# Softmax-weighted neighbourhood layer, then a spline and SiLU convolution

A Trainium2 kernel in Tile, and a series of changes to it. Each change is traced through the code, then its result is given.

`layer0` walks strips of `SW` columns: TensorE forms logits in `lg`, ScalarE exponentiates them, Pool multiplies them by `u`, VectorE sums numerator and denominator into `nd`, and Pool subtracts the negated quotient from `xc`, which is stored to `x1s`. `layer1` reads `x1s` back in units of `RU` rows, builds spline features in `ring` and SiLU values in the three rotating `sl` tiles, and accumulates both through TensorE into `yp`. The pools of `layer1` reuse the SBUF bytes of the closed pools of `layer0`, so their first writes wait for earlier tiles to be released. `in_order` chains the instructions of each engine, `marks` lets the head of `layer1` start beside the tail of `layer0`, and `behind` adds single edges between the two. A flag computed before the layers chooses between an arm without and an arm with a subtracted maximum.

## The inputs

The reference program's inputs, by name, type and shape:

~~~text
x: float32 [4, 16, 256, 256]
L0_conv_conv_w: float32 [400, 16, 3, 3]
L0_conv_conv_b: float32 [400]
L1_conv_base_weight: float32 [16, 16, 9, 9]
L1_conv_spline_weight: float32 [16, 16, 9, 9, 8]
L1_conv_spline_scaler: float32 [16, 16, 9, 9]
L1_conv_bias_weight: float32 [16]
~~~

## The kernel

This version passes the check below. Parts that the changes do not touch are left out, as marked.

~~~python
from contextlib import ExitStack
from functools import partial
from itertools import chain
import concourse.bass as bass
import concourse.tile as tile
from concourse import mybir
from concourse._compat import with_exitstack
from concourse.hw_specs import get_activation_tables
from concourse.masks import make_identity
F32 = mybir.dt.float32
F32R = mybir.dt.float32r
AF = mybir.ActivationFunctionType
ALU = mybir.AluOpType
AX = mybir.AxisListType
PSUM = bass.MemoryType.PSUM
DRAM = bass.MemoryType.DRAM
@with_exitstack
def conv_preact_kernel(
    ctx: ExitStack,
    tc: tile.TileContext,
    x: bass.AP,
    conv_wt: bass.AP,
# ... lines 23 to 29 left out
):
    nc = tc.nc
    B, C, H, W = x.shape
    G = 8
    GC = C // G
    P = 128
    NH = H // P
    K = 5
    KK = K * K
    NL = C * KK
    PAD = K // 2
    HP = H + 2 * PAD
    NS = 8
    EPS = 1e-5
    SW = 32
    NST = W // SW
    SP = SW + 2 * PAD
    CI = 8
    CX = 128
    JG = 4
    LAG = 1
    RP = P + 2
    CT = (W + 2) * RP
    QC = 4
    QW = W // (P // QC)
    QG = 4
    RT = 2
    NT = P // (RT * C)
    RD = RT + 2
    RU = 16
    NU = H // RU
    SROWS = (0, 1, 3, 2)
    LAG1 = 2
    const = ctx.enter_context(tc.tile_pool(name="const", bufs=1))
    dram = ctx.enter_context(tc.tile_pool(name="dram", bufs=1, space=DRAM))
    hs = [dram.tile([NST, HP, C, SP], F32, name=f"hs{b}") for b in range(B)]
    hst = [[dram.tile([C, CT], F32, name=f"hst{b}_{h}") for h in range(NH)] for b in range(B)]
    hsl = [[dram.tile([C, 2, CT], F32, name=f"hsl{b}_{h}") for h in range(NH)] for b in range(B)]
    CP = H * W + 1024
    x1s = [dram.tile([C, CP], F32, name=f"x1s{b}") for b in range(B)]
    ones = const.tile([P, P], F32, name="ones")
    nc.vector.memset(ones, 1.0 / P)
    mhalf = const.tile([P, G], F32, name="mhalf")
    nc.vector.memset(mhalf, -0.5)
    ub = const.tile([P, 1], F32, name="ub")
    ubrow = const.tile([1, C, NS], F32, name="ubrow")
    for s in range(NS):
        nc.vector.memset(ubrow[:, :, s : s + 1], 3.5 - s)
    ident = const.tile([P, P], F32, name="ident")
    make_identity(nc, ident)
    sel = const.tile([C, C, NS], F32, name="sel")
    nc.vector.tensor_copy(sel, ident[0:C, 0:C].unsqueeze(2).to_broadcast([C, C, NS]))
    onec = const.tile([P, 1], F32, name="onec")
    nc.vector.memset(onec, 1.0)
    flag = const.tile([1, 1], mybir.dt.int32, name="flag")
    gsel_sb = const.tile([P, G], F32, name="gsel_sb")
    nc.sync.dma_start(gsel_sb, gsel)
    bias_sb = const.tile([P, 1], F32, name="bias_sb")
    nc.sync.dma_start(bias_sb[0 : 6 * C], bias_w)
    nc.sync.dma_start(bias_sb[6 * C : P], bias_w[0 : P - 6 * C])
    wm = const.tile([P, K, C, K], F32, name="wm")
    KT = 6 * C + 1
    wn = const.tile([KT, K, C, K], F32R, name="wn")
    wt = const.tile([P, RD, 3, RT, C], F32, name="wt")
    nc.gpsimd.memset(wt, 0.0)
    ws = const.tile([P, 3, RT, C], F32, name="ws")
# ... lines 96 to 99 left out
    edge = const.tile([P, 5], F32, name="edge")
    stat1 = ctx.enter_context(tc.tile_pool(name="stat1", bufs=1))
    NK = NH * W // CX
    st1 = [const.tile([P, 2, G, NK], F32, name=f"st1_{b}") for b in range(B)]
    def group_stats(pool, psum, st, name):
        mv = pool.tile([P, G, 2], F32, name=f"mv_{name}", tag="mv")
        for g in range(G):
            nc.vector.bn_aggr(mv[:, g, :], st[:, g].rearrange("p n s -> p (n s)"))
        mps = psum.tile([P, G], F32, name=f"mps_{name}", tag="qp")
        nc.tensor.matmul(mps, lhsT=ones, rhs=mv[:, :, 0], start=True, stop=True)
        mean = pool.tile([P, G], F32, name=f"mean_{name}", tag="mean")
        nc.vector.tensor_copy(mean, mps)
        d = pool.tile([P, G], F32, name=f"d_{name}", tag="d")
# ... lines 113 to 115 left out
        vps = psum.tile([P, G], F32, name=f"vps_{name}", tag="qp")
        nc.tensor.matmul(vps, lhsT=ones, rhs=d, start=True, stop=True)
        var = pool.tile([P, G], F32, name=f"var_{name}", tag="var")
        nc.vector.tensor_scalar(var, vps, EPS, None, ALU.add)
        rstd = pool.tile([P, G], F32, name=f"rstd_{name}", tag="rstd")
        nc.gpsimd.tensor_tensor(rstd, var, mhalf, ALU.pow)
        return mean, rstd
    def minus_r(r1, t):
        nc.vector.tensor_scalar(r1, t, 1.0, 1.0, ALU.min, ALU.subtract)
    def spline(f, t, r1, s2, s1, given=False):
        nc.scalar.activation(s2, t, AF.Square, bias=2.0, scale=-1.0)
        if not given:
            nc.scalar.activation(r1, t, AF.Relu, bias=1.0, scale=-1.0)
        nc.scalar.activation(s1, r1, AF.Square, scale=2.0)
        nc.vector.scalar_tensor_tensor(s2, t, 2.0, s2, ALU.subtract, ALU.mult)
        nc.vector.tensor_mul(s1, s1, r1)
        nc.vector.scalar_tensor_tensor(
            f, s2, 0.0, s1, ALU.min, ALU.subtract if given else ALU.add
        )
    def scales(b, psum):
        def small(n, name):
            return stat1.tile([P, n], F32, name=f"{name}_{b}", tag=f"{name}{b % 2}")
        sums, d, mz, p = small(2 * G, "sums"), small(G, "d"), small(G, "mz"), small(G, "p")
        q = stat1.tile([P, 6], F32, name=f"q_{b}", tag=f"q{b}")
# ... lines 140 to 172 left out
    nrm = [const.tile([P, 2, G], F32, name=f"nrm{b}") for b in range(B)]
    nrz = [const.tile([P, 2, G], F32, name=f"nrz{b}") for b in range(B)]
    NIM = 3
    def norm_tiles(prep):
        xps = [prep.tile([P, QC, W + 2 * PAD], F32, name=f"xp{h}", bufs=1) for h in range(NH)]
        tts, his, los = [
            [prep.tile([P, NH, QG, RP], d, name=f"{v}{n}", bufs=1) for n in range(2)]
# ... lines 180 to 184 left out
        for t in (*tts, *his, *los):
            t = t if t.dtype == F32 else t.bitcast(F32)
            nc.gpsimd.memset(t[:, 0, :, 0:1], 0.0)
            nc.gpsimd.memset(t[:, NH - 1, :, RP - 1 :], 0.0)
        return prep, xps, tts, his, los
    zero = const.tile([PAD * C, max(RP, NST * SP)], F32, name="zero")
    nc.vector.memset(zero, 0.0)
    zpad = const.tile([P, QC, PAD], F32, name="zpad")
# ... lines 193 to 208 left out
    def normalize(b, ptr, tiles, held=None, copier=None):
# ... lines 210 to 212 left out
        def move():
            for f in [f for i, f in moves if i <= 0]:
                f()
            moves[:] = [(i - 1, f) for i, f in moves if i > 0]
        def load(q, h):
            if held is None and q < C // QC:
                nc.sync.dma_start(
                    xps[h][:, :, PAD : PAD + W],
                    x[b, q * QC : (q + 1) * QC, h * P : (h + 1) * P, :].rearrange(
                        "c p w -> p c w"),
                )
        def put_rows(q, h, hsp):
            r0 = PAD + h * P
            nc.sync.dma_start(
                hs[b][:, r0 : r0 + P, q * QC : (q + 1) * QC, :].rearrange(
                    "s r c w -> r s (c w)"),
                hsp.rearrange("p s c w -> p s (c w)"),
            )
# ... lines 231 to 245 left out
        def border(t):
            nc.scalar.copy(t[:, 1, :, 0:1], t[:, 0, :, P : P + 1])
            nc.scalar.copy(t[:, 0, :, RP - 1 :], t[:, 1, :, 1:2])
        hts = {}
        def rows(q):
            for h in range(NH):
                xp = xps[h] if held is None else held[h][:, q * QC : (q + 1) * QC]
                hsp = prep.tile([P, NST, QC, SP], F32, name=f"hsp{b}_{q}_{h}", tag="hsp")
                ht = prep.tile([P, QW, W // QW, QC], F32, name=f"ht{b}_{q}_{h}", tag=f"ht{h}")
                hts[q, h] = ht
                for k in range(QC // GC):
# ... lines 257 to 267 left out
                    if k == QC // GC - 1:
                        nc.scalar.copy(hsp[:, 0, :, 0:PAD], zpad)
                        nc.scalar.copy(hsp[:, NST - 1, :, PAD + SW :], zpad)
                        moves.append((4, partial(put_rows, q, h, hsp)))
                    yield
                    nc.scalar.activation(
# ... lines 274 to 277 left out
                    if k == QC // GC - 1:
                        moves.append((4, partial(load, q + 1, h)))
                    yield
        def columns(q, n, h):
            tp = ptr.tile([P, QG, P], F32, name=f"tp{b}_{q}_{n}_{h}", tag="tp")
            def copy(t, to):
                to(t[:, h, :, 1 : 1 + P], tp)
                if h == 0:
                    to(t[:, 1, :, 0:1], tp[:, :, P - 1 :])
                else:
                    to(t[:, 0, :, RP - 1 :], tp[:, :, 0:1])
# ... lines 289 to 299 left out
            if h == NH - 1:
                moves.append((5, partial(border, los[n])))
                moves.append((9, partial(put_columns, q, n)))
            yield
            yield
# ... lines 305 to 308 left out
        yield
        for _ in rows(0):
            move()
            yield
        for q in range(C // QC):
            ahead = rows(q + 1) if q + 1 < C // QC else iter(())
            for n in range(QW // QG):
                for h in range(NH):
                    for k, _ in enumerate(columns(q, n, h)):
                        if k % 3 == 2:
                            next(ahead, None)
                        move()
                        yield
# ... lines 322 to 327 left out
    with tc.tile_pool(name="prep0", bufs=2) as prep, tc.tile_pool(
        name="pre", bufs=1
    ) as pre, tc.tile_pool(
        name="xin", bufs=3
    ) as xin, tc.tile_pool(name="stat", bufs=2) as stat, tc.tile_pool(
        name="pstat", bufs=1, space=PSUM
    ) as pstat, tc.tile_pool(name="ptr0", bufs=3, space=PSUM) as ptr0:
        tiles = norm_tiles(prep)
        held = [pre.tile([P, C, W + 2 * PAD], F32, name=f"held{h}") for h in range(NH)]
        def load_x(n):
            b, h = divmod(n, NH)
            if b == 0:
                t = held[h][:, :, PAD : PAD + W]
                nc.gpsimd.memset(held[h][:, :, 0:PAD], 0.0)
                nc.gpsimd.memset(held[h][:, :, PAD + W :], 0.0)
            else:
                t = xin.tile([P, C, W], F32, name=f"xin_{n}", tag="xin")
            nc.sync.dma_start(t, x[b, :, h * P : (h + 1) * P, :].rearrange("c p w -> p c w"))
            return t
        loaded = [load_x(n) for n in range(5)]
        wr = pre.tile([P, NL], F32, name="wr")
# ... lines 349 to 353 left out
        wnr = pre.tile([KT, NL], F32, name="wnr")
# ... lines 355 to 364 left out
        sw = pre.tile([P, 3, 9, nm], F32, name="sw")
        ss = pre.tile([P, 3, 9, nm], F32, name="ss")
# ... lines 367 to 375 left out
        bw = pre.tile([nm, 9, nm], F32, name="bw")
        nc.gpsimd.dma_start(bw, base_w)
        ups = pstat.tile([P, 1], F32, name="ups", tag="hps")
# ... lines 379 to 384 left out
        wps = pstat.tile([1, NL], F32, name="wps", tag="wps")
        def prepare0():
            def places(t):
                return t.rearrange("p (c m d) -> p m c d", c=C, m=K)
            wp = pre.tile([KT, K, C, K], F32, name="wp")
            for m in range(K):
                nc.gpsimd.tensor_copy(wm[:, m], places(wr)[:, m])
                nc.gpsimd.tensor_copy(wp[:, m], places(wnr)[:, m])
            whi = pre.tile([KT, K, C, K], F32R, name="whi")
# ... lines 394 to 397 left out
            aw = pre.tile([P, 2, NL], F32, name="aw")
            nc.scalar.activation(aw[:, 0], wr, AF.Square)
            nc.scalar.activation(aw[0:KT, 1], wnr, AF.Square)
            times = pre.tile([KT, 1], F32, name="times")
# ... lines 402 to 406 left out
        def prepare1():
            nc.gpsimd.tensor_mul(sw, sw, ss)
            wc = pre.tile([P, 3, nm], F32, name="wc")
# ... lines 410 to 414 left out
            wb1 = pre.tile([nm, nm], F32, name="wb1")
# ... lines 416 to 426 left out
        hm = pre.tile([P, B * NH], F32, name="hm")
        xq = pre.tile([P, C, W], F32R, name="xq")
        idr = pre.tile([P, P], F32R, name="idr")
        nc.scalar.copy(idr, ident)
        ahead = iter(())
        for b in range(B):
            st = stat.tile([P, G, NH * (GC if b == 0 else 1), 6], F32, name=f"st0_{b}", tag=f"st0{min(b, 1)}")
            for hf in range(NH):
                n = b * NH + hf
                t = loaded.pop(0)
                for g in range(G):
# ... lines 438 to 440 left out
                    else:
# ... lines 442 to 444 left out
                        )
                    next(ahead, None)
                    next(ahead, None)
                nc.scalar.activation(xq, t, AF.Square)
                sq = pstat.tile([P, W], F32, name=f"sq_{n}", tag="sq")
# ... lines 450 to 453 left out
                nc.vector.tensor_reduce(hm[:, n : n + 1], sq, AX.X, ALU.max)
                next(ahead, None)
                if n >= NH and n + 3 < B * NH:
                    loaded.append(load_x(n + 3))
            mean, rstd = group_stats(stat, pstat, st, f"x{b}")
            nc.vector.tensor_copy(nrm[b][:, 0], rstd)
# ... lines 460 to 462 left out
            ms = stat.tile([P, 2], F32, name=f"ms_{b}", tag="ms")
# ... lines 464 to 477 left out
            if b == 0:
                ahead = normalize(0, ptr0, tiles, held, nc.vector.tensor_copy)
                next(ahead)
        for _ in ahead:
            pass
        hm1 = pre.tile([P, 1], F32, name="hm1")
        nc.vector.tensor_reduce(hm1, hm, AX.X, ALU.max)
        hps = pstat.tile([1, P], F32, name="hps", tag="hps")
        nc.tensor.matmul(hps, lhsT=hm1, rhs=ident, start=True, stop=True)
        bd = pre.tile([1, 3], F32, name="bd")
# ... lines 488 to 492 left out
        nc.vector.tensor_copy(flag, bd[:, 2:3])
    def in_order(first, last):
        for i in nc.cur_bb.bb.instructions[first:]:
            if isinstance(i, (mybir.BassTileRelease, mybir.BassTilePoolBoundary)):
                continue
            if i.engine in last:
                behind(i, last[i.engine])
            last[i.engine] = i.name
        return last
    def behind(i, name):
        tc.add_manual_dep(
            i, name,
            mybir.DependencyInfo(
                mybir.DependencyClass.NoSync, mybir.DependencyReason.DATA
            ),
            reason="order",
        )
    def newest(engine):
        return [i for i in nc.cur_bb.bb.instructions if i.engine == engine][-1]
    SPE, ACTE, DVEE, POOLE = (
        mybir.EngineType.SP, mybir.EngineType.Activation, mybir.EngineType.DVE,
        mybir.EngineType.Pool,
    )
    def layer0(shift):
        arm = "g" if shift else ""
        marks = {}
        first = len(nc.cur_bb.bb.instructions)
        with tc.tile_pool(name=f"prep{arm}", bufs=2) as prep, tc.tile_pool(
            name=f"im{arm}", bufs=NIM
        ) as imp, tc.tile_pool(name=f"l0{arm}", bufs=2) as l0, tc.tile_pool(
            name=f"nd{arm}", bufs=3
        ) as ndp, tc.tile_pool(name=f"x1{arm}", bufs=3) as x1p, tc.tile_pool(name=f"ptr{arm}", bufs=1, space=PSUM) as ptr, tc.tile_pool(
            name=f"plog{arm}", bufs=3, space=PSUM
        ) as plog, tc.tile_pool(name=f"prc{arm}", bufs=1, space=PSUM) as prc:
            ans = [imp.tile([KT, CI * RP], F32R, name=f"an{n}{arm}", bufs=1) for n in range(NIM)]
# ... lines 528 to 532 left out
            def load_im(n):
# ... lines 534 to 536 left out
                am = imp.tile([P, CI * RP], F32, name=f"am{n}{arm}", tag="am")
# ... lines 538 to 549 left out
                for r in (0, 2 * C):
# ... lines 551 to 556 left out
                    )
                return am, an
            def load_u(n):
                b, hf, s = strips[n]
                u = l0.tile([P, K, C, SP], F32, name=f"u_{n}{arm}", tag="u")
                for m in range(K):
                    r0 = hf * P + m
                    nc.sync.dma_start(u[:, m], hs[b][s, r0 : r0 + P])
                return u
            def load_xc(n):
                b, hf, s = strips[n]
                xc = x1p.tile([P, C, CX], F32, name=f"xc_{n}{arm}", tag="xc")
                nc.sync.dma_start(
                    xc, x[b, :, hf * P : (hf + 1) * P, s * SW : s * SW + CX].rearrange(
                        "c p w -> p c w")
                )
                return xc
            waiting, later, seeds = [], [], []
            def after(k, f, *args):
                later.append([k, partial(f, *args)])
            def step():
                due = [f for k, f in later if k == 0]
                later[:] = [[k - 1, f] for k, f in later if k > 0]
                for f in due:
                    f()
            def sums():
                nd, j, e, done = waiting.pop(0)
                nc.vector.tensor_reduce(
                    nd[:, :, :, j : j + JG].rearrange("p t c j -> p t j c"),
                    e.rearrange("p t j m c d -> p t j c m d"),
                    AX.XY, ALU.add,
                )
                if done is not None:
                    done()
            def finish(n, nd, xc):
                after(LAG + 2, seed, n, nd, xc)
            def seed(n, nd, xc):
                r = prc.tile([P, C, SW], F32, name=f"r_{n}{arm}", tag="r")
                nc.scalar.activation(r, nd[:, 0], AF.Ln)
                seeds[:1] = [newest(ACTE)]
                nc.scalar.activation(r, r, AF.Exp, scale=-1.0)
                after(1, divide, n, nd, xc, r)
            def divide(n, nd, xc, r):
                nc.vector.tensor_mul(nd[:, 0], nd[:, 0], r)
                nc.vector.scalar_tensor_tensor(r, nd[:, 0], 2.0, r, ALU.subtract, ALU.mult)
                nc.vector.tensor_mul(nd[:, 1], nd[:, 1], r)
                after(LAG + 3, apply, n, nd, xc)
            def apply(n, nd, xc):
                w0 = strips[n][2] * SW % CX
                v = xc[:, :, w0 : w0 + SW]
                nc.gpsimd.tensor_sub(v, v, nd[:, 1])
                seeds[1:] = [newest(POOLE)]
                if w0 + SW == CX:
                    if n == len(strips) - 1:
                        store(n, xc)
                        after(1, last_statistics, n, xc)
                    else:
                        for g in range(G):
                            after(1 + g, statistics, n, xc, g)
                        after(2, store, n, xc)
            def columns_of(n):
                b, hf, s = strips[n]
                return hf * (W // CX) + s * SW // CX
            def statistics(n, xc, g):
                b, hf, s = strips[n]
                z = x1p.tile([P, GC * CX], F32, name=f"z_{n}_{g}{arm}", tag="z", bufs=1)
                v = xc[:, g * GC : (g + 1) * GC, :].rearrange("p c w -> p (c w)")
                for t, f in enumerate((AF.Identity, AF.Square)):
                    nc.scalar.activation(
                        z, v, f, scale=nrm[b][:, 0, g : g + 1], bias=nrm[b][:, 1, g : g + 1],
                        accum_out=st1[b][:, t, g, columns_of(n) : columns_of(n) + 1],
                    )
            def last_statistics(n, xc):
                b, k = strips[n][0], columns_of(n)
                bs = stat1.tile([P, G, 6], F32, name=f"bs{arm}", tag="bs")
                mv = stat1.tile([P, G, 2], F32, name=f"mv{arm}", tag="mv")
                sq = stat1.tile([P, 2, G], F32, name=f"sq{arm}", tag="sq")
                for g in range(G):
                    nc.vector.bn_stats(
                        bs[:, g], xc[:, g * GC : (g + 1) * GC, :].rearrange("p c w -> p (c w)")
                    )
                for g in range(G):
                    nc.vector.bn_aggr(mv[:, g], bs[:, g])
                mul, add = nc.gpsimd.tensor_mul, nc.gpsimd.tensor_add
                mz, vz = sq[:, 0], sq[:, 1]
                mul(mz, mv[:, :, 0], nrm[b][:, 0])
                add(mz, mz, nrm[b][:, 1])
                mul(vz, mv[:, :, 1], nrm[b][:, 0])
                mul(vz, vz, nrm[b][:, 0])
                nc.gpsimd.tensor_scalar(st1[b][:, 0, :, k], mz, float(GC * CX), None, ALU.mult)
                mul(mz, mz, mz)
                add(vz, vz, mz)
                nc.gpsimd.tensor_scalar(st1[b][:, 1, :, k], vz, float(GC * CX), None, ALU.mult)
            def store(n, xc):
                b, hf, s = strips[n]
                c0 = s * SW + SW - CX
                v = x1s[b][:, 0 : H * W].rearrange("c (p w) -> p c w", w=W)
                queue = nc.gpsimd if n == len(strips) - 1 else nc.scalar
                queue.dma_start(v[hf * P : (hf + 1) * P, :, c0 : c0 + CX], xc)
            nc.scalar.add_instruction(
                mybir.InstLoadActFuncSet(
# ... lines 658 to 664 left out
            us = [load_u(0)]
            ims.append(load_im(1))
            nxc, xc = load_xc(0), None
            ahead = iter(())
            for n, (b, hf, s) in enumerate(strips):
                if (hf, s) == (0, 0):
# ... lines 671 to 673 left out
                    if b == B - 1:
                        bank = ptr.tile([P, QG, P], F32, name=f"ps{arm}", tag="tp")
                        first_scales = [scales(k, partial(lambda k: bank[:, k], k)) for k in range(2)]
                last = (hf, s) == (NH - 1, NST - 1)
                if last:
                    for _ in ahead:
                        pass
                u = us.pop(0)
                if s * SW % CX == 0:
                    xc = nxc
                nd = ndp.tile([P, 2, C, SW], F32, name=f"nd_{n}{arm}", tag="nd")
                for j in range(0, SW, JG):
                    if j % CI == 0:
                        k = n * nci + j // CI
                        if k + 2 < len(strips) * nci:
                            ims.append(load_im(k + 2))
                        am, an = ims.pop(0)
                    if j == SW // 2:
                        if n + 1 < len(strips):
                            us.append(load_u(n + 1))
                        if s * SW % CX == 2 * SW and n + 2 < len(strips):
                            nxc = load_xc(n + 2)
                    e = l0.tile([P, 2, JG, K, C, K], F32, name=f"e_{n}_{j}{arm}", tag="e", bufs=LAG + 3)
                    for j1 in range(0, JG, 2):
                        lg = plog.tile([P, 2, 512], F32, name=f"lg_{n}_{j}_{j1}{arm}", tag="lg")
# ... lines 699 to 709 left out
                        if shift:
                            mx = l0.tile([P, 2, C], F32, name=f"mx_{n}_{j}_{j1}{arm}", tag="mx")
# ... lines 712 to 718 left out
                                    ap=[mx.ap[0], [0, K], [1, C], [0, K]],
                                )
                                nc.vector.tensor_tensor(e[:, 0, j1 + i], v, w, ALU.subtract)
                            nc.scalar.activation(ev, ev, AF.Exp)
                        else:
                            nc.scalar.activation(ev, lg[:, :, :NL], AF.Exp)
                    uv = bass.AP(
                        tensor=u.tensor, offset=u.offset + j,
                        ap=[u.ap[0], [1, JG], [SP, K * C], [1, K]],
                    )
                    nc.gpsimd.tensor_tensor(
                        e[:, 1].rearrange("p j m c d -> p j (m c) d"),
                        e[:, 0].rearrange("p j m c d -> p j (m c) d"), uv, ALU.mult,
                    )
                    done = partial(finish, n, nd, xc) if j + JG == SW else None
                    waiting.append((nd, j, e, done))
                    if len(waiting) > LAG:
                        sums()
                    step()
                    next(ahead, None)
                    if b == B - 1 and j % (SW // 2) == 0 and s > 0:
                        next(first_scales[j // (SW // 2)], None)
                if n == len(strips) - NST // 2:
                    marks[SPE] = newest(SPE).name
                if n == len(strips) - 3:
                    marks[ACTE] = newest(ACTE).name
            while waiting:
                sums()
            for e in (DVEE, POOLE):
                marks[e] = newest(e).name
            while later:
                step()
            return in_order(first, {}), marks, seeds
    def layer1(arm, last, marks, seeds):
        first = len(nc.cur_bb.bb.instructions)
        with ExitStack() as pools:
            def pool(name, bufs=1, **kw):
                return pools.enter_context(tc.tile_pool(name=f"{name}{arm}", bufs=bufs, **kw))
            def temps(name, rows):
                p = pool(name)
                return [p.tile([P, rows, W], F32, name=f"{name}{k}{arm}") for k in range(3)]
            def fixed(name, shape, n=1):
                p = pool(name)
                t = [p.tile(shape, F32, name=f"{name}{k}{arm}") for k in range(n)]
                return t
            XT = [P, RU + 1, W]
            xt0, tmp0, tmp1 = fixed("xta", XT), temps("ta", RU // 2 + 1), temps("tb", RU // 2)
            xt1, pad = fixed("xtb", XT), fixed("pad", [P, W + 2])[0]
            ring = fixed("ring", [P, 3 * RU + 2, W + 2])[0]
            SL = [P, RU // RT, W + 2]
            sl = fixed("sl", SL, 2)
            xtt = xt0 + xt1 + fixed("xtc", XT)
            sl += fixed("slc", SL)
            yop = pool("yo", 3)
            pstat = pool("pstat1", space=PSUM)
            py = pool("py", 4, space=PSUM)
            units = [(b, u) for b in range(B) for u in range(NU)]
            def rows(t, dims, r):
                return bass.AP(tensor=t.tensor, offset=t.offset + r * W, ap=dims)
            def span(u):
                return 1 if u == 0 else 2, RU + 1 if u == NU - 1 else RU + 2
            def halves(u):
                lo, hi = span(u)
                mid = (lo + hi + 1) // 2
                return lo, ((lo, mid), (mid, hi))
            def place(n):
                b, u = units[n]
                return (2 * (b % 2) + u) % 3 * RU
            def load_x(n, half):
                b, u = units[n]
                lo, hs = halves(u)
                a, z = hs[half]
                nc.sync.dma_start(
                    xtt[n % 3][:, a - lo : z - lo, :],
                    rows(x1s[b], [[CP, C], [0, NS], [1, (z - a) * W]], u * RU - 1 + a),
                )
            def load_tiles(n):
                b, u = units[n]
                t = sl[n % 3][P // 2 :, :, 1 : W + 1]
                for p, q in outside(u):
                    nc.gpsimd.memset(t[p : p + C, q], 0.0)
                for k, d in enumerate(SROWS):
                    q0 = 1 if (u, d) == (0, 0) else 0
                    q1 = RU // RT - (1 if (u, d) == (NU - 1, RD - 1) else 0)
                    nc.sync.dma_start(
                        t[k * C : (k + 1) * C, q0:q1, :],
                        rows(x1s[b], [[CP, C], [RT * W, q1 - q0], [1, W]], u * RU - 1 + d + q0 * RT),
                    )
            def outside(u):
                return [
                    (SROWS.index(d) * C, q)
                    for at, d, q in ((0, 0, 0), (NU - 1, RD - 1, RU // RT - 1)) if u == at
                ]
            def silu(n):
                b, u = units[n]
                t = sl[n % 3][0 : P // 2, :, 1 : W + 1]
                nc.scalar.activation(
                    t, sl[n % 3][P // 2 :, :, 1 : W + 1], AF.Silu,
                    scale=sc[b][0][P // 2 :], bias=sc[b][1][P // 2 :],
                )
                for p, q in outside(u):
                    nc.gpsimd.memset(t[p : p + C, q], 0.0)
            def features(n, between):
                b, u = units[n]
                lo, hs = halves(u)
                r0 = place(n)
                parts = [
                    (a, z, xtt[n % 3][:, a - lo : z - lo], [t[:, 0 : z - a, :] for t in tmp])
                    for (a, z), tmp in zip(hs, (tmp0, tmp1))
                ]
                def distance(a, z):
                    t = xtt[n % 3][:, a - lo : z - lo]
                    nc.scalar.activation(t, t, AF.Abs, scale=sc[b][2], bias=sc[b][3])
                if n > 0:
                    distance(lo, hs[1][1])
                    minus_r(parts[1][3][0], parts[1][2])
                for k, (a, z, xt, tmp) in enumerate(parts):
                    if n == 0:
                        distance(a, z)
                    if k == 1:
                        between()
                    spline(ring[:, r0 + a : r0 + z, 1 : W + 1], xt, *tmp, given=n > 0 and k == 1)
            def halo(n):
                b, u = units[n]
                r0 = place(n)
                if u == 0:
                    nc.gpsimd.tensor_copy(ring[:, r0, :], pad)
                elif r0 == 0:
                    nc.sync.dma_start(ring[:, 0:2, :], ring[:, 3 * RU : 3 * RU + 2, :])
                if u == NU - 1:
                    nc.gpsimd.tensor_copy(ring[:, r0 + RU + 1, :], pad)
            waiting = []
            def put(lag=LAG1):
                if len(waiting) >= lag:
                    b, u, yp = waiting[0]
                    yo = yop.tile([P, 2, W], F32, name=f"yo_{b}_{u}{arm}", tag="yo")
                    nc.vector.tensor_scalar(yo, yp, bias_sb, None, ALU.add)
                    waiting[0] = b, u, yo
            def store(lag=LAG1):
                if len(waiting) >= lag:
                    b, u, yo = waiting.pop(0)
                    for g in range(2):
                        nc.sync.dma_start(
                            rows(out[b], [[W, 8], [H * W, C], [1, W]], u * RU + 8 * g), yo[:, g]
                        )
            def outputs(n):
                b, u = units[n]
                yp = py.tile([P, 2, W], F32, name=f"yp_{n}{arm}", tag="yp")
                M, r0 = RT * C, place(n)
                for k, (d, e) in enumerate((d, e) for d in range(RD) for e in range(3)):
                    for t in range(NT):
                        nc.tensor.matmul(
                            yp[t * M : (t + 1) * M],
                            lhsT=wt[:, d, e].rearrange("p r o -> p (r o)"),
                            rhs=ring[:, r0 + t * RT + d : r0 + t * RT + d + 9 : 8, e : e + W],
                            start=k == 0, stop=False,
                        )
                for e in range(3):
                    for t in range(NT):
                        v = slice(0, P if e == 1 else P // 2)
                        nc.tensor.matmul(
                            yp[t * M : (t + 1) * M],
                            lhsT=ws[v, e].rearrange("p r o -> p (r o)"),
                            rhs=sl[n % 3][v, t : t + NT + 1 : NT, e : e + W],
                            start=False, stop=e == 2,
                        )
                waiting.append((b, u, yp))
            more = chain(*(
                scales(b, lambda: pstat.tile([P, 2 * G], F32, name=f"ps{arm}", tag="ps"))
                for b in range(2, B)
            ))
            for half in range(2):
                load_x(0, half)
            load_tiles(0)
            for half in range(2):
                load_x(1, half)
            load_tiles(1)
            nc.gpsimd.tensor_copy(pad, edge[:, 4:5].to_broadcast([P, W + 2]))
            for e in (0, W + 1):
                nc.gpsimd.tensor_copy(
                    ring[:, :, e : e + 1],
                    edge[:, 4:5].unsqueeze(2).to_broadcast([P, 3 * RU + 2, 1]),
                )
            def sides(t):
                for e in (0, W + 1):
                    nc.gpsimd.memset(t[:, :, e : e + 1], 0.0)
            halo(0)
            set_up = newest(POOLE).name
            for t in sl[:2]:
                sides(t)
            features(0, put)
            first_silu = len(nc.cur_bb.bb.instructions)
            silu(0)
            for n in range(len(units)):
                if n % 2:
                    next(more, None)
                if n > 0:
                    features(n, put)
                    silu(n)
                    halo(n)
                if n + 2 < len(units):
                    for half in range(2):
                        load_x(n + 2, half)
                store()
                if 0 < n < len(units) - 1:
                    load_tiles(n + 1)
                outputs(n)
                if n == 0:
                    sides(sl[2])
            for _ in range(LAG1):
                put(1)
                store(1)
            order = {e: i for e, i in last.items() if e not in marks}
            in_order(first, order | marks)
            behind(seeds[1], set_up)
            behind(seeds[0], next(
                i for i in nc.cur_bb.bb.instructions[first_silu - 1 :: -1] if i.engine == ACTE
            ).name)
            behind(
                next(i for i in nc.cur_bb.bb.instructions[first_silu:] if i.engine == ACTE),
                last[ACTE],
            )
    fast = nc.values_load(
        flag[0:1, 0:1], min_val=0, max_val=1,
        skip_runtime_bounds_check_because="a comparison's result",
    )
    with tc.If(fast > 0) as small_logits:
        layer1("", *layer0(False))
    with small_logits.Else():
        layer1("g", *layer0(True))
def kernel(x, L0_conv_conv_w, L0_conv_conv_b, L1_conv_base_weight, L1_conv_spline_weight,
           L1_conv_spline_scaler, L1_conv_bias_weight):
    import numpy as np
    import concourse.bacc as bacc
    from concourse.bass_utils import run_bass_kernel_spmd
    C = 16
    def taps(w):
        w = np.asarray(w)
        w = w.reshape(C, C, 9, 3, 3, -1).transpose(3, 1, 2, 5, 4, 0)
        return w.reshape(3 * C, 9, -1, 3 * C)
    cw = np.asarray(L0_conv_conv_w)
    gsel = np.zeros((128, 8), np.float32)
    gsel[np.arange(128), np.arange(128) % C // 2] = 1.0
    ins = {
        "x": np.asarray(x),
        "conv_wt": cw.transpose(3, 2, 1, 0).reshape(3, 3 * C, -1),
        "conv_b": np.asarray(L0_conv_conv_b).reshape(1, -1),
        "base_w": taps(L1_conv_base_weight)[:, :, 0],
        "spl_w": taps(L1_conv_spline_weight),
        "spl_s": taps(L1_conv_spline_scaler)[:, :, 0],
        "bias_w": np.tile(np.asarray(L1_conv_bias_weight), 6).reshape(-1, 1),
# ... lines 970 to 973 left out
    for name, a in ins.items():
        a = np.ascontiguousarray(a)
        arrays[f"in_{name}_dram"] = a
        args.append(
            nc.dram_tensor(f"in_{name}_dram", a.shape, F32, kind="ExternalInput").ap()
        )
    args.append(nc.dram_tensor("out_0_dram", ins["x"].shape, F32, kind="ExternalOutput").ap())
    with tile.TileContext(nc) as tc:
        conv_preact_kernel(tc, *args)
    r = run_bass_kernel_spmd(nc, [arrays], core_ids=[0])
    return r.results[0]["out_0_dram"]
~~~

## The check

Each version is built for the chip and then run in the instruction-level simulator with its race detector on. The run must end, and the outputs must be finite and agree with the reference within bounds. A version can fail by a data race (a PSUM bank conflict among them), a semaphore race, a deadlock, NaN or inf, wrong values, a read of memory that it has not written, or a refusal by the build. The simulator fills memory that was never written with NaN and refuses most reads of bytes that still belong to an earlier tile. Tile gives a tile its slot at its first write; tiles of one tag take their slots in the order in which the code first writes them, while other ready work may be reordered; a deadlock over slots is found when the kernel is built.

## Change 1, to the kernel above

~~~diff
--- before.py
+++ after.py
@@ -608,12 +608,11 @@
                 seeds[1:] = [newest(POOLE)]
                 if w0 + SW == CX:
                     if n == len(strips) - 1:
-                        store(n, xc)
                         after(1, last_statistics, n, xc)
                     else:
                         for g in range(G):
                             after(1 + g, statistics, n, xc, g)
-                        after(2, store, n, xc)
+                    after(2, store, n, xc)
             def columns_of(n):
                 b, hf, s = strips[n]
                 return hf * (W // CX) + s * SW // CX
@@ -754,21 +753,21 @@
         with ExitStack() as pools:
             def pool(name, bufs=1, **kw):
                 return pools.enter_context(tc.tile_pool(name=f"{name}{arm}", bufs=bufs, **kw))
-            def temps(name, rows):
+            def temps(name):
                 p = pool(name)
-                return [p.tile([P, rows, W], F32, name=f"{name}{k}{arm}") for k in range(3)]
+                return [p.tile([P, RU // 2 + 1, W], F32, name=f"{name}{k}{arm}") for k in range(3)]
             def fixed(name, shape, n=1):
                 p = pool(name)
                 t = [p.tile(shape, F32, name=f"{name}{k}{arm}") for k in range(n)]
                 return t
             XT = [P, RU + 1, W]
-            xt0, tmp0, tmp1 = fixed("xta", XT), temps("ta", RU // 2 + 1), temps("tb", RU // 2)
+            xt0, tmp0, tmp1 = fixed("xta", XT), temps("ta"), temps("tb")
             xt1, pad = fixed("xtb", XT), fixed("pad", [P, W + 2])[0]
             ring = fixed("ring", [P, 3 * RU + 2, W + 2])[0]
             SL = [P, RU // RT, W + 2]
-            sl = fixed("sl", SL, 2)
+            sl = fixed("sl", SL)
             xtt = xt0 + xt1 + fixed("xtc", XT)
-            sl += fixed("slc", SL)
+            sl += fixed("slb", SL, 2)
             yop = pool("yo", 3)
             pstat = pool("pstat1", space=PSUM)
             py = pool("py", 4, space=PSUM)
@@ -892,7 +891,6 @@
             load_tiles(0)
             for half in range(2):
                 load_x(1, half)
-            load_tiles(1)
             nc.gpsimd.tensor_copy(pad, edge[:, 4:5].to_broadcast([P, W + 2]))
             for e in (0, W + 1):
                 nc.gpsimd.tensor_copy(
@@ -903,9 +901,9 @@
                 for e in (0, W + 1):
                     nc.gpsimd.memset(t[:, :, e : e + 1], 0.0)
             halo(0)
-            set_up = newest(POOLE).name
             for t in sl[:2]:
                 sides(t)
+            set_up = newest(POOLE).name
             features(0, put)
             first_silu = len(nc.cur_bb.bb.instructions)
             silu(0)
@@ -920,11 +918,12 @@
                     for half in range(2):
                         load_x(n + 2, half)
                 store()
-                if 0 < n < len(units) - 1:
+                if n + 1 < len(units):
                     load_tiles(n + 1)
                 outputs(n)
                 if n == 0:
-                    sides(sl[2])
+                    for t in sl[1:]:
+                        sides(t)
             for _ in range(LAG1):
                 put(1)
                 store(1)
~~~

The change defers the last strip's store, evens `temps`, regroups `sl` into pools of one and two, moves `load_tiles(1)` into the loop, takes `set_up` after `sides` of `sl[:2]`, and repeats `sides(sl[1])`. Two things are to be checked: whether `set_up` can complete before the last `tensor_sub` in `apply`, and whether `sides` on `sl[1:]` leaves columns loaded by `load_tiles(1)` intact.

`apply` runs last for the last strip, so `seeds[1]` is that strip's `tensor_sub`, and `behind(seeds[1], set_up)` starts it after `set_up`. `set_up` is now the last memset of `sides(sl[1])`. `sl[1]` is the first tile of `slb`, and these memsets are its first writes, because `load_tiles(1)` is traced later. At W = 256 the `layer1` pools before `slb` take 168,448 bytes, and `slb` takes 16,512 more. In `layer0`, `prep`, `im` and `l0` take 158,080 bytes, `nd` 12,288, and `x1` starts at 170,368. `slb` therefore lies over the end of `nd` and the start of `x1`.

The circle closes there. The memset on `sl[1]` waits for the tiles of `nd` and `x1`; the last `xc` is released after `store` and `last_statistics`; both follow the `tensor_sub` that writes `xc`; that `tensor_sub` waits for `set_up`, which is that memset's successor in the same `sides` call.

`sides` writes columns 0 and `W + 1`, and `load_tiles(1)` writes `1 : W + 1`. The repeated call leaves the loaded columns intact, but the schedule cannot be completed.

Verdict: it deadlocks.

Result: the version deadlocked.

~~~text
DeadlockException: Deadlock detected!
  line 980, in kernel: with tile.TileContext(nc) as tc:
~~~

## Change 2, to the kernel above

~~~diff
--- before.py
+++ after.py
@@ -608,12 +608,11 @@
                 seeds[1:] = [newest(POOLE)]
                 if w0 + SW == CX:
                     if n == len(strips) - 1:
-                        store(n, xc)
                         after(1, last_statistics, n, xc)
                     else:
                         for g in range(G):
                             after(1 + g, statistics, n, xc, g)
-                        after(2, store, n, xc)
+                    after(2, store, n, xc)
             def columns_of(n):
                 b, hf, s = strips[n]
                 return hf * (W // CX) + s * SW // CX
@@ -754,21 +753,21 @@
         with ExitStack() as pools:
             def pool(name, bufs=1, **kw):
                 return pools.enter_context(tc.tile_pool(name=f"{name}{arm}", bufs=bufs, **kw))
-            def temps(name, rows):
+            def temps(name):
                 p = pool(name)
-                return [p.tile([P, rows, W], F32, name=f"{name}{k}{arm}") for k in range(3)]
+                return [p.tile([P, RU // 2 + 1, W], F32, name=f"{name}{k}{arm}") for k in range(3)]
             def fixed(name, shape, n=1):
                 p = pool(name)
                 t = [p.tile(shape, F32, name=f"{name}{k}{arm}") for k in range(n)]
                 return t
             XT = [P, RU + 1, W]
-            xt0, tmp0, tmp1 = fixed("xta", XT), temps("ta", RU // 2 + 1), temps("tb", RU // 2)
+            xt0, tmp0, tmp1 = fixed("xta", XT), temps("ta"), temps("tb")
             xt1, pad = fixed("xtb", XT), fixed("pad", [P, W + 2])[0]
             ring = fixed("ring", [P, 3 * RU + 2, W + 2])[0]
             SL = [P, RU // RT, W + 2]
-            sl = fixed("sl", SL, 2)
+            sl = fixed("sl", SL)
             xtt = xt0 + xt1 + fixed("xtc", XT)
-            sl += fixed("slc", SL)
+            sl += fixed("slb", SL, 2)
             yop = pool("yo", 3)
             pstat = pool("pstat1", space=PSUM)
             py = pool("py", 4, space=PSUM)
@@ -892,7 +891,6 @@
             load_tiles(0)
             for half in range(2):
                 load_x(1, half)
-            load_tiles(1)
             nc.gpsimd.tensor_copy(pad, edge[:, 4:5].to_broadcast([P, W + 2]))
             for e in (0, W + 1):
                 nc.gpsimd.tensor_copy(
@@ -903,9 +901,9 @@
                 for e in (0, W + 1):
                     nc.gpsimd.memset(t[:, :, e : e + 1], 0.0)
             halo(0)
-            set_up = newest(POOLE).name
             for t in sl[:2]:
                 sides(t)
+            set_up = newest(POOLE).name
             features(0, put)
             first_silu = len(nc.cur_bb.bb.instructions)
             silu(0)
@@ -920,7 +918,7 @@
                     for half in range(2):
                         load_x(n + 2, half)
                 store()
-                if 0 < n < len(units) - 1:
+                if n + 1 < len(units):
                     load_tiles(n + 1)
                 outputs(n)
                 if n == 0:
~~~

The change defers the last strip's `store`, evens `temps`, splits `sl` into pools `sl` and `slb`, issues `load_tiles(1)` inside the loop, and takes `set_up` after both early `sides` calls. Two things are to be checked: whether all three `sl` tiles have edge columns written before `outputs` reads them, and whether the memory under `sl[:2]` is free without the `tensor_sub` held behind `set_up`.

`sides` writes columns 0 and `W + 1` over all 128 partitions. It is called on `sl[0]` and `sl[1]` before `features(0, put)`, and on `sl[2]` when `n == 0`, ahead of `outputs(2)`. `load_tiles` and `silu` write only `1 : W + 1`, so in the code's order every edge column is zeroed before its first read.

`sl[0]` sits alone in pool `sl`, at bytes 142,784 to 151,040 for W = 256, under the old `l0`, which ends at 158,080. It is free once the last `sums` and the last Pool multiply are done. `sl[1]` opens `slb` at byte 168,448, where the old `nd` ends and `x1` begins (170,368). Its first write is the memset in `sides(sl[1])`, and `set_up` is the second memset of that call.

That first memset waits for the release of the last `xc`. The release waits for `store`, `store` waits for the last strip's `tensor_sub`, and `behind(seeds[1], set_up)` makes the `tensor_sub` wait for `set_up`. `set_up` stands after the first memset in the Pool chain, so none of the four can start: the build deadlocks.

Verdict: it deadlocks.

Result: the version deadlocked.

~~~text
DeadlockException: Deadlock detected!
  line 979, in kernel: with tile.TileContext(nc) as tc:
~~~

## Change 3, to the kernel above

~~~diff
--- before.py
+++ after.py
@@ -608,12 +608,11 @@
                 seeds[1:] = [newest(POOLE)]
                 if w0 + SW == CX:
                     if n == len(strips) - 1:
-                        store(n, xc)
                         after(1, last_statistics, n, xc)
                     else:
                         for g in range(G):
                             after(1 + g, statistics, n, xc, g)
-                        after(2, store, n, xc)
+                    after(2, store, n, xc)
             def columns_of(n):
                 b, hf, s = strips[n]
                 return hf * (W // CX) + s * SW // CX
@@ -754,21 +753,21 @@
         with ExitStack() as pools:
             def pool(name, bufs=1, **kw):
                 return pools.enter_context(tc.tile_pool(name=f"{name}{arm}", bufs=bufs, **kw))
-            def temps(name, rows):
+            def temps(name):
                 p = pool(name)
-                return [p.tile([P, rows, W], F32, name=f"{name}{k}{arm}") for k in range(3)]
+                return [p.tile([P, RU // 2 + 1, W], F32, name=f"{name}{k}{arm}") for k in range(3)]
             def fixed(name, shape, n=1):
                 p = pool(name)
                 t = [p.tile(shape, F32, name=f"{name}{k}{arm}") for k in range(n)]
                 return t
             XT = [P, RU + 1, W]
-            xt0, tmp0, tmp1 = fixed("xta", XT), temps("ta", RU // 2 + 1), temps("tb", RU // 2)
+            xt0, tmp0, tmp1 = fixed("xta", XT), temps("ta"), temps("tb")
             xt1, pad = fixed("xtb", XT), fixed("pad", [P, W + 2])[0]
             ring = fixed("ring", [P, 3 * RU + 2, W + 2])[0]
             SL = [P, RU // RT, W + 2]
-            sl = fixed("sl", SL, 2)
+            sl = fixed("sl", SL)
             xtt = xt0 + xt1 + fixed("xtc", XT)
-            sl += fixed("slc", SL)
+            sl += fixed("slb", SL, 2)
             yop = pool("yo", 3)
             pstat = pool("pstat1", space=PSUM)
             py = pool("py", 4, space=PSUM)
@@ -892,7 +891,6 @@
             load_tiles(0)
             for half in range(2):
                 load_x(1, half)
-            load_tiles(1)
             nc.gpsimd.tensor_copy(pad, edge[:, 4:5].to_broadcast([P, W + 2]))
             for e in (0, W + 1):
                 nc.gpsimd.tensor_copy(
@@ -904,8 +902,7 @@
                     nc.gpsimd.memset(t[:, :, e : e + 1], 0.0)
             halo(0)
             set_up = newest(POOLE).name
-            for t in sl[:2]:
-                sides(t)
+            sides(sl[0])
             features(0, put)
             first_silu = len(nc.cur_bb.bb.instructions)
             silu(0)
@@ -920,11 +917,12 @@
                     for half in range(2):
                         load_x(n + 2, half)
                 store()
-                if 0 < n < len(units) - 1:
+                if n + 1 < len(units):
                     load_tiles(n + 1)
                 outputs(n)
                 if n == 0:
-                    sides(sl[2])
+                    for t in sl[1:]:
+                        sides(t)
             for _ in range(LAG1):
                 put(1)
                 store(1)
~~~

The change defers the last strip's `store`, evens `temps`, splits `sl` into pools `sl` and `slb`, moves `load_tiles(1)` into the loop, and leaves only `sides(sl[0])` before `features(0, put)`. Two things are to be checked: whether `pad` and `ring` get memory without waiting on the `tensor_sub` behind `set_up`, and whether `sides` on `sl[1:]` precedes the reads in `outputs(1)` and `outputs(2)`.

`set_up` is the copy in `halo(0)`; ahead of it on Pool `layer1` has the memset of `load_tiles(0)` on `sl[0]`, the `pad` copy and the two `ring` edge copies. At W = 256 the tiles of `prep`, `im` and `l0` take 58,880 + 24,960 + 74,240 = 158,080 bytes, and `nd` and `x1` come after them. `pad`, `ring` and `sl` occupy bytes 90,112 to 151,040, all over `l0`, whose `u` and `e` are last read by the Pool multiply and by `sums`, both before the final `marks`. The `tensor_sub` reads only `xc` and `nd`, so `set_up` needs nothing from it. Of `layer1`, the last `Ln` waits only for the activations of `features(0, put)` on `xta`, `ta` and `tb`, below byte 72,704, over `prep` and `im`, and for the loads that feed them.

`sides(sl[1])` and `sides(sl[2])` are traced after `outputs(0)`, before `outputs(1)` and `outputs(2)`, and Tile makes each matmul wait for the memsets it reads. They follow `set_up`, so they may wait for `nd` and `xc`. Later loads and `silu` write `1 : W + 1`, so the zeros last.

Verdict: it passes the check.

Result: the version passed the check.

## Change 4, on top of change 3

~~~diff
--- before.py
+++ after.py
@@ -593,7 +593,7 @@
             def seed(n, nd, xc):
                 r = prc.tile([P, C, SW], F32, name=f"r_{n}{arm}", tag="r")
                 nc.scalar.activation(r, nd[:, 0], AF.Ln)
-                seeds[:1] = [newest(ACTE)]
+                seeds.append(newest(ACTE))
                 nc.scalar.activation(r, r, AF.Exp, scale=-1.0)
                 after(1, divide, n, nd, xc, r)
             def divide(n, nd, xc, r):
@@ -605,7 +605,6 @@
                 w0 = strips[n][2] * SW % CX
                 v = xc[:, :, w0 : w0 + SW]
                 nc.gpsimd.tensor_sub(v, v, nd[:, 1])
-                seeds[1:] = [newest(POOLE)]
                 if w0 + SW == CX:
                     if n == len(strips) - 1:
                         after(1, last_statistics, n, xc)
@@ -747,8 +746,8 @@
                 marks[e] = newest(e).name
             while later:
                 step()
-            return in_order(first, {}), marks, seeds
-    def layer1(arm, last, marks, seeds):
+            return in_order(first, {}), marks, seeds[-1]
+    def layer1(arm, last, marks, seed):
         first = len(nc.cur_bb.bb.instructions)
         with ExitStack() as pools:
             def pool(name, bufs=1, **kw):
@@ -765,9 +764,9 @@
             xt1, pad = fixed("xtb", XT), fixed("pad", [P, W + 2])[0]
             ring = fixed("ring", [P, 3 * RU + 2, W + 2])[0]
             SL = [P, RU // RT, W + 2]
-            sl = fixed("sl", SL)
+            sl = fixed("sl", SL, 2)
             xtt = xt0 + xt1 + fixed("xtc", XT)
-            sl += fixed("slb", SL, 2)
+            sl += fixed("slc", SL)
             yop = pool("yo", 3)
             pstat = pool("pstat1", space=PSUM)
             py = pool("py", 4, space=PSUM)
@@ -901,8 +900,8 @@
                 for e in (0, W + 1):
                     nc.gpsimd.memset(t[:, :, e : e + 1], 0.0)
             halo(0)
-            set_up = newest(POOLE).name
-            sides(sl[0])
+            for t in sl[:2]:
+                sides(t)
             features(0, put)
             first_silu = len(nc.cur_bb.bb.instructions)
             silu(0)
@@ -921,15 +920,13 @@
                     load_tiles(n + 1)
                 outputs(n)
                 if n == 0:
-                    for t in sl[1:]:
-                        sides(t)
+                    sides(sl[2])
             for _ in range(LAG1):
                 put(1)
                 store(1)
             order = {e: i for e, i in last.items() if e not in marks}
             in_order(first, order | marks)
-            behind(seeds[1], set_up)
-            behind(seeds[0], next(
+            behind(seed, next(
                 i for i in nc.cur_bb.bb.instructions[first_silu - 1 :: -1] if i.engine == ACTE
             ).name)
             behind(
~~~

The change passes `layer1` only the last `Ln` as `seed`, drops the `set_up` dependency, puts `sl[1]` back in pool `sl`, and zeroes the sides of `sl[:2]` before `features(0, put)`. Two things are to be checked: whether the last `tensor_sub` and the early `sides` memsets can be ordered on Pool without deadlock, and whether `seeds[-1]` is the last strip's `Ln`.

Pool `sl` now holds two tiles, bytes 142,784 to 159,296 at W = 256, and `nd` starts at 158,080. `sl[1]` therefore ends over `nd`, so its first write, the memset in `sides(sl[1])`, may wait for `nd` and so for the last `tensor_sub`; the order below holds even if the memset of `load_tiles(0)`, earlier on Pool, waited for it too. The `tensor_sub` is chained only behind Pool work of `layer0`, since no edge to `set_up` remains. Its data comes from `divide`, which needs the last `Ln`, held behind the last activation of `features(0, put)`. For `n == 0` those activations use, of the tiles of the `layer1` pools, only `xt0`, `tmp0` and `tmp1`, below byte 72,704, and `load_x(0, half)` precedes `load_tiles(0)` on SP. No Pool instruction of `layer1` is among their inputs, so the order runs one way: activations, `Ln`, `divide`, `tensor_sub`, memsets.

Every `seed` call appends one `Ln`, `apply` no longer writes the list, and the calls come in strip order with equal delays. The last strip's `seed` runs in the closing `while later` loop, so `seeds[-1]` is its `Ln`. `sides(sl[2])` still precedes `outputs(2)`.

Verdict: it passes the check.

Result: the version passed the check.

## Change 5, on top of change 3

~~~diff
--- before.py
+++ after.py
@@ -921,8 +921,7 @@
                     load_tiles(n + 1)
                 outputs(n)
                 if n == 0:
-                    for t in sl[1:]:
-                        sides(t)
+                    sides(sl[2])
             for _ in range(LAG1):
                 put(1)
                 store(1)
~~~

The change replaces the loop that calls `sides` on `sl[1:]` after `outputs(0)` with a single call on `sl[2]`. Two things are to be checked: whether `sl[2]` has its edge columns written before `outputs(2)` reads them, and whether columns 0 and `W + 1` of `sl[1]` are written before the matmuls of `outputs(1)` read them.

`sides(sl[2])` runs when `n == 0` and writes columns 0 and `W + 1` on all partitions. `load_tiles(2)` and `silu(2)` later write `1 : W + 1`, and `outputs(2)` comes after. `sl[2]` is complete when it is read.

`sl[1]` is `slb0`. `load_tiles(1)` writes its partitions 64 to 127 and `silu(1)` partitions 0 to 63, both only in columns `1 : W + 1`; `sides` is called for `sl[0]` and `sl[2]` alone. In `outputs(1)` the matmul with e = 0 and t = 0 reads `sl[n % 3][v, t : t + NT + 1 : NT, e : e + W]`, which is rows 0 and 4, columns 0 to 255, of partitions 0 to 63. Column 0 has no writer.

At W = 256 `slb0` starts at byte 168,448, so those elements lie at 168,448 and 172,576. The first is in the old `nd` (158,080 to 170,368), the second in an `xc` of `x1`. The bytes still belong to earlier tiles, and the simulator refuses the read. A chip would multiply stale `layer0` values by `ws` into the edge columns.

Verdict: it reads memory that it has not written, or goes out of bounds.

Result: the version read memory that it had not written, or went out of bounds.

~~~text
RuntimeError: Attempt to read data for sbuf tensor slb0_12656 (id: 1227) accessed memory that's potentially conflicting with
  - xc_60_11704 (line 568, id: 1131)
  - nd_61_12091 (line 683, id: 1165)
~~~
